# A change to a kernel

A Trainium2 kernel in raw Bass. Each change is traced through the code before it is run; then its result is given, and at the end why.

## The inputs

From the reference program:

~~~python
kernel_name = 'mk_decoder_preln_d1_seqx_r4_f136d1'
~~~

The reference program's inputs, by name, type and shape:

~~~text
x: float32 [4, 512, 256]
ctx_1024: float32 [4, 512, 256]
L0_attn_W_in: float32 [768, 256]
L0_attn_conv_w: float32 [384, 1, 4]
L0_attn_conv_b: float32 [384]
L0_attn_W_g: float32 [768, 384]
L0_attn_b_g: float32 [768]
L0_attn_forget_base: float32 [384]
L0_attn_W_out: float32 [256, 384]
L0_xattn_wq: float32 [256, 256]
L0_xattn_bq: float32 [256]
L0_xattn_wk: float32 [256, 256]
L0_xattn_bk: float32 [256]
L0_xattn_wv: float32 [256, 256]
L0_xattn_bv: float32 [256]
L0_xattn_wo: float32 [256, 256]
L0_xattn_bo: float32 [256]
L0_xattn_pos_bias: float32 [512, 512]
L0_xattn_gamma: float32 [256]
L0_xattn_beta: float32 [256]
L0_xattn_w1: float32 [256, 1024]
L0_xattn_b1: float32 [1024]
L0_xattn_w2: float32 [1024, 256]
L0_xattn_b2: float32 [256]
L0_ffn_wqkv: float32 [2, 256, 1536]
L0_ffn_q_scale: float32 [2, 64]
L0_ffn_k_scale: float32 [2, 64]
L0_ffn_wo: float32 [2, 512, 256]
L0_ffn_ln_g: float32 [2, 256]
L0_ffn_ln_b: float32 [2, 256]
L0_ffn_w1: float32 [2, 256, 1364]
L0_ffn_b1: float32 [2, 1364]
L0_ffn_w2: float32 [2, 682, 256]
L0_ffn_b2: float32 [2, 256]
~~~

## The kernel

This version passes the check below. Parts that the changes do not touch are left out, as marked.

~~~python
from contextlib import ExitStack
import concourse.bass as bass
from concourse import mybir
F32 = mybir.dt.float32
F32R = mybir.dt.float32r
ALU = mybir.AluOpType
ACT = mybir.ActivationFunctionType
AX_X = mybir.AxisListType.X
P = 128
NB, T, D = 4, 512, 256
TT = T // P
NT = NB * TT
# ... lines 13 to 18 left out
LAYERS, HEADS, DH = 2, 8, 64
INNER = HEADS * DH
# ... lines 21 to 25 left out
WM_PIECE = 356
WM_QUARTER = WM_PIECES * WM_PIECE
# ... lines 28 to 45 left out
def build(nc, x, ctx_in, cols_in, rows_in, w_in, w_gate, w_out, wq, wk, wv, wo_x, pos_bias,
          w1_x, w2_x, lcols_in, qk_scale, rope, wqkv, wo_l, wm_l, out):
    with ExitStack() as ctx:
        def sb(name, shape, dt=F32, stack=ctx):
            return stack.enter_context(nc.sbuf_tensor(name, shape, dt))
        def signals(names):
            return [ctx.enter_context(nc.semaphore(n)) for n in names.split()]
        bank = [ctx.enter_context(nc.psum_tensor(f"bank{i}", [P, 512], F32)) for i in range(8)]
        stream = sb("stream", [P, NT, D])
# ... lines 55 to 66 left out
        inner = sb("inner", [P, NT, D])
# ... lines 68 to 84 left out
        emb = sb("emb", [P, NT, D], stack=st12)
# ... lines 86 to 128 left out
        lrstd = sb("lrstd", [P, 2, TT], stack=st2)
        st2.close()
        st12.close()
        wqkv_hi = sb("wqkv_hi", [P, KD, 3 * INNER], F32R)
        wqkv_lo = sb("wqkv_lo", [P, KD, 3 * INNER], F32R)
        x_hi = sb("x_hi", [P, KD * (T + 1)], F32R)
        x_lo = sb("x_lo", [P, KD * (T + 1)], F32R)
        x_tile = sb("x_tile", [P, 2, D])
        rope_l = sb("rope_l", [P, 4, TT, DH])
        q_t = sb("q_t", [P, KI, P])
        squares = sb("squares", [P, 2, INNER])
        rot = sb("rot", [P, 4, INNER])
        wm_hi = sb("wm_hi", [P, WM_COLS], F32R)
        wm_lo = sb("wm_lo", [P, WM_COLS], F32R)
        q_tok = sb("q_tok", [P, 2, INNER])
        k_tok = sb("k_tok", [P, 2, INNER])
        norms = sb("norms", [P, 3, 2 * HEADS])
        q_rnorm = sb("q_rnorm", [P, 4, HEADS])
        row_max = sb("row_max", [P, 2, HEADS])
        row_bias = sb("row_bias", [P, 2, HEADS])
        row_sum = sb("row_sum", [P, 2, HEADS])
        row_rsum = sb("row_rsum", [P, HEADS])
        v_tok = sb("v_tok", [P, TT, INNER])
        w1_last_hi = sb("w1_last_hi", [P, KD, G_LAST + HLAST], F32R)
        w1_last_lo = sb("w1_last_lo", [P, KD, G_LAST + HLAST], F32R)
        last_hi = sb("last_hi", [P, T], F32R)
# ... lines 155 to 160 stand in the diff
        o_t = sb("o_t", [P, KI, P], stack=st_att)
        k_t = sb("k_t", [P, KI, T], stack=st_att)
        scores = sb("scores", [P, 2, 2, 2 * P], stack=st_att)
        probs = sb("probs", [P, 2, 2, 2 * P], stack=st_att)
        probs_t = sb("probs_t", [P, 2, 4, P], stack=st_att)
        st_att.close()
        hidden = sb("hidden", [P, 2, T])
        hidden_hi = sb("hidden_hi", [P, KH - 1, T], F32R)
        hidden_lo = sb("hidden_lo", [P, KH - 1, T], F32R)
        (x0_in, xr_in, col_in, w1s_in, wg_in, wor_in, aft_in, ctx_sem, pos_in, mlp_in, rows_sem) = signals(
            "x0_in xr_in col_in w1s_in wg_in wor_in aft_in ctx_sem pos_in mlp_in rows_sem")
        (pool_ready, fb_step, fb_vec, ready_consts) = signals("pool_ready fb_step fb_vec ready_consts")
        (n_stats, n_aggr, n_eps, n_rstd, n_norm) = signals("n_stats n_aggr n_eps n_rstd n_norm")
        (a_tp, a_tp_out, a_full, a_thf, a_th, a_gelu, a_exp, a_sq, a_beta, a_tap0, a_tap, a_conv,
         a_xs0, a_xs, a_scan, a_gh, a_o, a_res) = signals(
            "a_tp a_tp_out a_full a_thf a_th a_gelu a_exp a_sq a_beta a_tap0 a_tap a_conv "
            "a_xs0 a_xs a_scan a_gh a_o a_res")
        (e_band, e_max, e_neg, e_exp, e_tp, e_tp_out) = signals("e_band e_max e_neg e_exp e_tp e_tp_out")
        (b_emb, b_embo, b_tp, b_tp_out, b_full, b_kmax, b_kbias, b_ek, b_ekv, b_eq, b_tk, b_tk_out, b_aft, b_den,
         b_rec, b_y, b_o, b_mix, b_ta, b_ta_out, b_relu, b_f1, b_ab2, b_f2, b_sum, b_x2, b_res) = signals(
            "b_emb b_embo b_tp b_tp_out b_full b_kmax b_kbias b_ek b_ekv b_eq b_tk b_tk_out b_aft b_den b_rec "
            "b_y b_o b_mix b_ta b_ta_out b_relu b_f1 b_ab2 b_f2 b_sum b_x2 b_res")
        (l_stats, l_aggr, l_eps, l_rstd, l_mid, a_out, l_out) = signals(
            "l_stats l_aggr l_eps l_rstd l_mid a_out l_out")
        (c_zero, c_tab, c_xs, c_xt, c_xt_out, c_p, c_sq, c_v, c_ss, c_clip, c_rn, c_rq, c_rope, c_add,
         c_kn, c_t, c_kt, c_qt, c_qk, c_tt, c_nb, c_ex, c_pt, c_pt_out, c_pv, c_ri, c_rb, c_rt, c_rt_out, c_ot_out,
         c_wo, c_res) = signals(
            "c_zero c_tab c_xs c_xt c_xt_out c_p c_sq c_v c_ss c_clip c_rn c_rq c_rope c_add c_kn c_t "
            "c_kt c_qt c_qk c_tt c_nb c_ex c_pt c_pt_out c_pv c_ri c_rb c_rt c_rt_out c_ot_out c_wo c_res")
        (d_shift, d_stats, d_aggr, d_eps, d_rstd, d_norm, d_tp, d_tp_out, d_w1, d_gelu, d_act, d_w2, d_res0) = signals(
            "d_shift d_stats d_aggr d_eps d_rstd d_norm d_tp d_tp_out d_w1 d_gelu d_act d_w2 d_res0")
        (rope_in, wqkv_in, wo_in, wm_in, wq_hi, wq_lo, wm_copied, wm_split, c_xt_lo, d_full, d_in_hi, d_in_lo,
# ... lines 193 to 199 stand in the diff
        w_raw = inner[:, :, :].rearrange("p n d -> p (n d)")
        C_ZERO = 2
        tiles = lambda b: bass.ts(b, TT) if not isinstance(b, int) else slice(b * TT, (b + 1) * TT)
        block = ctx.enter_context(nc.Block())
        xv = x.rearrange("b (t p) d -> p (b t) d", p=P)
        ov = out.rearrange("b (t p) d -> p (b t) d", p=P)
        cv = ctx_in.rearrange("b (t p) d -> p (b t) d", p=P)
        def wait_alone(engine, sem, value):
            engine.wait_ge(sem, value)
            if not isinstance(value, int):
                engine.nop(nofuse=True)
        @block.sync
        def _(sp):
            sp.dma_start(stream[:, 0:TT, :], xv[:, 0:TT, :]).then_inc(x0_in, 16)
            sp.dma_start(cols[:, :], cols_in).then_inc(col_in, 16)
            sp.dma_start(w_raw[:, 0:WIN_COLS], w_in.rearrange("p k n -> p (k n)")).then_inc(w1s_in, 16)
            sp.dma_start(w_raw[:, WIN_COLS:WIN_COLS + WG_COLS], w_gate.rearrange("p k n -> p (k n)"))\
                .then_inc(wg_in, 16)
            sp.dma_start(stream[:, TT:NT, :], xv[:, TT:NT, :]).then_inc(xr_in, 16)
            sp.dma_start(w_out_sb[:, :, :], w_out).then_inc(wor_in, 16)
            sp.dma_start(ew[:, :, :], pos_bias).then_inc(pos_in, 16)
            sp.dma_start(rows[:, :, :], rows_in).then_inc(rows_sem, 16)
            sp.dma_start(w_o[:, :, :], wo_x).then_inc(aft_in, 16)
            sp.dma_start(w_2[:, :, :], w2_x).then_inc(mlp_in, 16)
            sp.dma_start(lcols[:, :, :], lcols_in).then_inc(rope_in, 16)
            sp.wait_ge(win_lo, 2 * KD)
            sp.wait_ge(wg_split, KR)
            for i, src in enumerate((wq, wk, wv)):
                sp.dma_start(w_raw[:, i * KD * D:(i + 1) * KD * D], src.rearrange("p k n -> p (k n)"))\
                    .then_inc(wx_in, 16)
            sp.dma_start(w_raw[:, 3 * KD * D:3 * KD * D + KD * FH], w1_x.rearrange("p k n -> p (k n)"))\
                .then_inc(wx_in, 16)
            sp.wait_ge(a_full, 12 * (NB - 1) + 2 * KR)
            sp.dma_start(emb[:, 0:NT - TT, :], cv[:, 0:NT - TT, :]).then_inc(ctx_sem, 16)
            sp.wait_ge(a_full, 12 * NB)
            sp.dma_start(emb[:, NT - TT:NT, :], cv[:, NT - TT:NT, :]).then_inc(ctx_last, 16)
            def load_att(l):
                sp.dma_start(w_stage[:, :], wqkv[l].rearrange("p k n -> p (k n)")).then_inc(wqkv_in, 16)
                if l:
                    sp.wait_ge(c_wo, l * NT)
                sp.dma_start(wo_sb[:, :, :], wo_l[l]).then_inc(wo_in, 16)
            def load_mlp(l, b):
                sp.dma_start(w_stage[:, 0:WM_QUARTER], wm_l[l, :, b * WM_QUARTER:(b + 1) * WM_QUARTER])\
# ... lines 243 to 252 stand in the diff
            load_att(0)
            for l in range(LAYERS):
                sp.wait_ge(wq_lo, 2 * 3 * (l + 1))
                for b in range(NB):
                    if b:
# ... lines 258 to 267 stand in the diff
                sp.dma_start(ov[:, b * TT:(b + 1) * TT, :], stream[:, b * TT:(b + 1) * TT, :]).then_inc(out_sem, 16)
            sp.wait_ge(out_sem, 16 * NB)
        @block.gpsimd
        def _(pool):
            pool.memset(ident[:, :], 0.0).then_inc(pool_ready, 1)
            pool.memset(minus_half[:, :], -0.5).then_inc(pool_ready, 1)
            pool.memset(raw[:, :, 0:TAPS - 1], 0.0).then_inc(pool_ready, 1)
            pool.memset(mask[:, :], 0.0).then_inc(pool_ready, 1)
            pool.memset(quarter[:, :], 0.25 * (1.0 + BETA_EPS)).then_inc(pool_ready, 1)
            pool.wait_ge(pool_ready, 5)
            pool.affine_select(out=ident[:, :], in_=ident[:, :], compare_op=ALU.not_equal, fill=1.0, base=0,
                               pattern=[[-1, P]], channel_multiplier=1).then_inc(ready_consts, 1)
            pool.affine_select(out=mask[:, :], in_=mask[:, :], compare_op=ALU.is_ge, fill=NEG, base=P,
                               pattern=[[-1, 2 * P]], channel_multiplier=1).then_inc(pool_ready, 1)
            pool.wait_ge(pool_ready, 6)
            pool.affine_select(out=mask[:, :], in_=mask[:, :], compare_op=ALU.is_ge, fill=NEG, base=0,
                               pattern=[[1, 2 * P]], channel_multiplier=-1).then_inc(ready_consts, 1)
            def rstd_of(n):
                wait_alone(pool, n_aggr, 4 * n + 4)
                pool.tensor_scalar(var_eps[:, :], mean_var[:, :, 1], 1.0, LN_EPS, ALU.mult, ALU.add)\
                    .then_inc(n_eps, 1)
                pool.wait_ge(n_eps, n + 1)
                pool.tensor_tensor(rstd[:, :], var_eps[:, :], minus_half[:, 0:TT], ALU.pow).then_inc(n_rstd, 1)
            def round_conv(b):
                for j in range(KR):
                    wait_alone(pool, a_conv, 3 * b + j + 1)
# ... lines 294 to 304 left out
            for n, (step, ch) in enumerate(((P, 1), (-P, -1))):
# ... lines 306 to 310 left out
            with pool.Fori(0, NB - 2) as b:
# ... lines 312 to 341 left out
            for i, (hi, lo) in enumerate(pieces):
                pool.tensor_scalar(hi, raw_piece(i, hi), 1.0, 0.0, ALU.mult, ALU.add).then_inc(wx_hi, 1)
            for i, (hi, lo) in enumerate(pieces[:3]):
# ... lines 345 to 353 left out
            for i, (hi, lo) in enumerate(pieces[3:]):
# ... lines 355 to 357 left out
            def finish(b, nxt, norm2):
# ... lines 359 to 362 left out
                if nxt:
                    rstd_affine(2 * b + 2, 0 if norm2 else 1)
                add_out(b)
                if nxt:
                    add_b2(b + 1)
                rstd_of(2 * b + NB + 3 if norm2 else b + 2 * NB)
            with pool.Fori(0, NB - 2) as b:
                finish(b, True, True)
            finish(NB - 2, True, False)
            def copy_tile(n, tile, par, batch_done):
# ... lines 373 to 375 left out
                pool.tensor_copy(x_tile[:, par, :], inner[:, tile, :]).then_inc(c_xs, 1)
            def rotate(n, par):
                for i, dst in enumerate((q_tok, k_tok)):
                    pool.wait_ge(c_rope, 6 * n + 3 * i + 3)
                    if not (isinstance(n, int) and n < 2):
                        pool.wait_ge(c_t, 2 * n - 2)
                    pool.tensor_tensor(dst[:, par, :], rot[:, 2 * i, :], rot[:, 2 * i + 1, :], ALU.add)\
                        .then_inc(c_add, 1)
            def spread_sums(n):
                pool.wait_ge(c_rt, n)
                wait_alone(pool, c_ri, n + 1)
                pool.tensor_copy(rsum_heads[:, :, :], row_rsum[:, :].unsqueeze(2).to_broadcast([P, HEADS, DH]))\
                    .then_inc(c_rb, 1)
            def rnorm(n, w):
                pool.wait_ge(c_ss, n + 1)
                if not (isinstance(n, int) and n == 0):
                    wait_alone(pool, c_kn, n)
                pool.tensor_scalar(norms[:, 1, :], norms[:, 0, :], 1e-24, 1.0, ALU.max, ALU.mult).then_inc(c_clip, 1)
                pool.wait_ge(c_clip, n + 1)
                pool.tensor_tensor(norms[:, 2, :], norms[:, 1, :], minus_half[:, :], ALU.pow).then_inc(c_rn, 1)
                wait_alone(pool, c_rn, n + 1)
                pool.tensor_scalar(q_rnorm[:, w, :], norms[:, 2, 0:HEADS], QK_SCALE, 0.0, ALU.mult, ALU.add)\
                    .then_inc(c_rq, 1)
            def split_mlp_weights(l, b, piece):
                m = l * NB + b
                src = w_stage[:, piece * WM_PIECE:(piece + 1) * WM_PIECE]
                dst = bass.ds(b * WM_QUARTER + piece * WM_PIECE, WM_PIECE)
                wait_alone(pool, wm_in, 16 * m + 16)
                pool.tensor_copy(wm_hi[:, dst], src).then_inc(wm_copied, 1)
# ... lines 405 to 410 stand in the diff
                    cols_of = src[:, 0:W1_COLS].bitcast(F32).rearrange("p (k n) -> p k n", k=KD)
                    pool.tensor_copy(dst[:, :, 0:HLAST], cols_of[:, :, HFULL:HID]).then_inc(w1_last, 1)
                    pool.tensor_copy(dst[:, :, G_LAST:G_LAST + HLAST], cols_of[:, :, HID + HFULL:2 * HID])\
                        .then_inc(w1_last, 1)
            def window(n, t, w, l, b, two, three):
                if three:
                    copy_tile(n + 3, t + 3, (w + 3) % 2, l * NB + b + 1 if w == 0 else l * NB + b + 2)
                if two:
                    rotate(n + 2, w % 2)
                elif w == 2:
                    mlp_rstd(l * NB)
                spread_sums(n)
                if two:
                    rnorm(n + 2, (w + 2) % TT)
                if w:
                    split_mlp_weights(l, b, w - 1)
            def mlp_rstd(m):
                wait_alone(pool, d_aggr, 4 * m + 4)
                pool.tensor_scalar(var_eps[:, :], mean_var[:, :, 1], 1.0, LN_EPS, ALU.mult, ALU.add)\
                    .then_inc(d_eps, 1)
                pool.wait_ge(d_eps, m + 1)
                pool.tensor_tensor(rstd[:, :], var_eps[:, :], minus_half[:, 0:TT], ALU.pow).then_inc(d_rstd, 1)
            pool.wait_ge(b_ta, KD * NB)
            pool.memset(x_hi[:, T:T + 1].bitcast(F32), 0.0).then_inc(c_zero, 1)
            pool.memset(x_lo[:, T:T + 1].bitcast(F32), 0.0).then_inc(c_zero, 1)
            copy_tile(0, 0, 0, 1)
            copy_tile(1, 1, 1, 1)
            rotate(0, 0)
            rnorm(0, 0)
            copy_tile(2, 2, 0, 1)
            rstd_affine(2 * NB - 1, 1)
            add_out(NB - 1)
            rotate(1, 1)
            rstd_of(3 * NB - 1)
            rnorm(1, 1)
            pool.wait_ge(c_rq, 2)
            for dst in (w1_last_hi[:, :, HLAST:G_LAST], w1_last_lo[:, :, HLAST:G_LAST], last_lo[:, :], last_hi[:, :]):
                pool.memset(dst.bitcast(F32), 0.0).then_inc(c_zero, 1)
            pool.wait_ge(c_zero, C_ZERO + 4)
            pool.memset(last_hi[32:64, :].bitcast(F32), 1.0).then_inc(c_zero, 1)
            pool.wait_ge(c_zero, C_ZERO + 5)
            pool.memset(shifted[0:1, 0, :], 0.0).then_inc(c_zero, 1)
            wait_alone(pool, c_zero, C_ZERO + 6)
            for l in range(LAYERS):
                n0 = l * NT
                window(n0, 0, 0, l, 0, True, True)
                with pool.Fori(0, NB - 1) as b:
                    for w in range(1, TT):
                        window(n0 + b * TT + w, b * TT + w, w, l, b, True, True)
# ... lines 460 to 465 stand in the diff
                if l < LAYERS - 1:
                    for w in range(3):
                        copy_tile(n0 + NT + w, w, w % 2, (l + 1) * NB + 1)
                    for w in range(2):
                        rotate(n0 + NT + w, w)
                        rnorm(n0 + NT + w, w)
            for b in range(NB):
                pool.wait_ge(b_res, NB * LAYERS + b + 1)
                pool.tensor_tensor(stream[:, tiles(b), :], stream[:, tiles(b), :], inner[:, tiles(b), :], ALU.add)\
                    .then_inc(out_sum, 1)
        @block.vector
        def _(dve):
            def norm_stats(n, b):
                for t in range(TT):
                    dve.bn_stats(stats[:, t, 0:6], stream[:, b * TT + t, :]).then_inc(n_stats, 1)
                for t in range(TT):
                    wait_alone(dve, n_stats, 4 * n + t + 1)
                    dve.bn_aggr(mean_var[:, t, :], stats[:, t, 0:6]).then_inc(n_aggr, 1)
            def norm_apply(n, b, to_inner):
                dve.wait_ge(n_rstd, n + 1)
                for t in range(TT):
                    dst = inner[:, b * TT + t, :] if to_inner else normed[:, t, :]
                    ins = dve.tensor_scalar(dst, stream[:, b * TT + t, :], mean_var[:, t, 0:1],
                                            rstd[:, t:t + 1], ALU.subtract, ALU.mult)
                    if not to_inner:
# ... lines 491 to 586 left out
            def lstat(i, s, src, done, of):
                for t in range(TT):
                    dve.wait_ge(done, of + t // 2 + 1)
                    dve.bn_stats(lstats[:, s, t, :], src[:, t, :]).then_inc(l_stats, 1)
# ... lines 591 to 593 left out
            def norm_affine(i, s, src, dst, order, done):
                for t in range(TT):
                    dve.wait_ge(l_aggr, 4 * i + t + 1)
                    dve.scalar_tensor_tensor(src[:, t, :], src[:, t, :], lmv[:, s, t, 0:1], rows[:, R_GAMMA, :],
                                             ALU.subtract, ALU.mult).then_inc(l_mid, 1)
                dve.wait_ge(l_rstd, i + 1)
                for t in range(TT):
                    dve.wait_ge(l_mid, 4 * order + t + 1)
                    dve.scalar_tensor_tensor(dst[:, t, :], src[:, t, :], lrstd[:, s, t:t + 1], rows[:, R_BETA, :],
# ... lines 603 to 623 left out
            for i, (half, k) in enumerate(((h, k) for h in (1, 0) for k in range(KD))):
# ... lines 625 to 660 left out
            with dve.Fori(1, NB - 2) as b:
# ... lines 662 to 714 left out
            with dve.Fori(0, NB - 2) as b:
                mixing(b, True)
            mixing(NB - 2, False)
            def tables(l):
                for i in range(4):
                    s = qk_scale_sb[:, l, i // 2, :].unsqueeze(1)
                    src = rope_sb[:, i, :, :]
                    dst = rope_l[:, i, :, :]
                    if i % 2:
                        for lo, other in ((0, DH // 2), (DH // 2, 0)):
                            dve.tensor_tensor(dst[:, :, lo:lo + DH // 2], src[:, :, lo:lo + DH // 2],
                                              s[:, :, other:other + DH // 2].to_broadcast([P, TT, DH // 2]),
                                              ALU.mult).then_inc(c_tab, 1)
                    else:
                        dve.tensor_tensor(dst, src, s.to_broadcast([P, TT, DH]), ALU.mult).then_inc(c_tab, 1)
            def rope_products(n, w, i):
                src = bank[i][:, :].rearrange("p (h d) -> p h d", d=DH)
# ... lines 732 to 735 left out
                dve.tensor_tensor(rot[:, 2 * i, :].rearrange("p (h d) -> p h d", d=DH), src, cos, ALU.mult)\
                    .then_inc(c_rope, 1)
                rotated = rot[:, 2 * i + 1, :].rearrange("p (h d) -> p h d", d=DH)
                for lo, other in ((0, DH // 2), (DH // 2, 0)):
                    sin = rope_l[:, 2 * i + 1, w:w + 1, lo:lo + DH // 2].to_broadcast([P, HEADS, DH // 2])
                    dve.tensor_tensor(rotated[:, :, lo:lo + DH // 2], src[:, :, other:other + DH // 2], sin,
                                      ALU.mult).then_inc(c_rope, 1)
            def sum_squares(n):
                dve.wait_ge(c_sq, 2 * n + 2)
                dve.wait_ge(c_clip, n)
                dve.tensor_reduce(norms[:, 0, :], squares[:, :, :].rearrange("p i (h d) -> p (i h) d", d=DH), AX_X,
                                  ALU.add).then_inc(c_ss, 1)
            def norm_keys(n, par):
                dve.wait_ge(c_add, 2 * n + 2)
                dve.wait_ge(c_rn, n + 1)
                k = k_tok[:, par, :].rearrange("p (h d) -> p h d", d=DH)
# ... lines 752 to 777 left out
                dve.tensor_tensor(o_t[:, :, :].rearrange("p c t -> p (c t)"), bank[3][:, :], rsum_t[:, :], ALU.mult)\
                    .then_inc(c_ot_out, 1)
            def att_residual(n, tile):
                dve.wait_ge(c_wo, n + 1)
                dve.tensor_tensor(inner[:, tile, :], inner[:, tile, :], bank[2][:, 0:D], ALU.add).then_inc(c_res, 1)
            def window(n, t, w, l, prev, one, two, three):
                masked(n, w, 0)
                masked(n, w, 1)
                if two:
                    rope_products(n + 2, (w + 2) % TT, 0)
                elif w == 2:
                    mlp_aggr(l * NB)
                if prev:
                    normalise(n - 1)
                if one:
                    norm_keys(n + 1, (w + 1) % 2)
                masked(n, w, 2)
                masked(n, w, 3)
                if prev:
                    att_residual(n - 1, t - 1)
                if two:
                    rope_products(n + 2, (w + 2) % TT, 1)
                invert_sums(n, w)
                if two:
                    sum_squares(n + 2)
                if three:
# ... lines 804 to 812 stand in the diff
                dve.wait_ge(c_xt_out, n + 1)
                columns = slice(w * P, (w + 1) * P)
                dve.tensor_tensor(x_lo[:, :].rearrange("p (c t) -> p c t", t=T + 1)[:, :, columns],
# ... lines 816 to 834 stand in the diff
                for c in range(KD):
                    dve.wait_ge(d_in_hi, 2 * m + c + 1)
                    dve.tensor_tensor(t_lo[:, c, :], h_t[:, c, :], t_hi[:, c, :].bitcast(F32), ALU.subtract)\
                        .then_inc(d_in_lo, 1)
            def split_qkv(l, i):
                for k in range(KD):
                    part = slice(i * INNER, (i + 1) * INNER)
                    dve.wait_ge(wq_hi, 6 * l + 2 * i + k + 1)
                    dve.tensor_tensor(wqkv_lo[:, k, part], w_stage[:, :].rearrange("p (k n) -> p k n", k=KD)[:, k, part],
                                      wqkv_hi[:, k, part].bitcast(F32), ALU.subtract).then_inc(wq_lo, 1)
            def ahead(l, step):
                n0 = l * NT
                if step == 0:
                    tables(l)
                elif step == 1:
                    split_qkv(l, 0)
                elif step == 2:
                    for w in range(2):
                        x_low(n0 + w, w, bank[w][:, 0:D])
                    split_qkv(l, 1)
                elif step == 3:
                    split_qkv(l, 2)
                elif step == 4:
                    dve.wait_ge(c_tab, 6 * l + 6)
                    rope_products(n0, 0, 0)
                elif step == 5:
                    rope_products(n0, 0, 1)
                    sum_squares(n0)
                elif step == 6:
                    norm_keys(n0, 0)
                    rope_products(n0 + 1, 1, 0)
                elif step == 7:
                    rope_products(n0 + 1, 1, 1)
# ... lines 868 to 874 stand in the diff
                    dve.wait_ge(d_hi, KH * m + j + 1)
                    dve.tensor_tensor(lo[0:r, :], hidden[0:r, j % 2, :], hi[0:r, :].bitcast(F32), ALU.subtract)\
                        .then_inc(d_act, 1)
                for j in range(KH):
                    r = P if j < KH - 1 else HLAST
                    up = bank[5 - 2 * (j % 2)] if j < KH - 1 else bank[2]
                    dve.wait_ge(d_w1, W1_GROUPS * m + (2 * j + 2 if j < KH - 1 else W1_GROUPS))
                    dve.wait_ge(d_gelu, KH * m + j + 1)
                    dve.scalar_tensor_tensor(hidden[0:r, j % 2, :], up[0:r, :],
                                             lcols[0:r, l, L_B1A + j:L_B1A + j + 1], hidden[0:r, j % 2, :], ALU.add,
                                             ALU.mult).then_inc(d_full, 1)
                    if j:
# ... lines 887 to 900 stand in the diff
                    ahead(l + 1, 5)
                for h in range(2):
                    if h and not nxt and l < LAYERS - 1:
                        ahead(l + 1, 6)
                    dve.wait_ge(d_w2, TT * m + 2 * h + 2)
                    s = inner[:, bass.ds(b * TT + 2 * h, 2), :]
                    dve.tensor_tensor(s, s, bank[6 + h][:, :].rearrange("p (t d) -> p t d", t=2), ALU.add)\
                        .then_inc((d_res0, b_res)[h], 1)
            dve.wait_ge(rope_in, 48)
            dve.tensor_copy(lcols[G_LAST:G_LAST + HLAST, :, L_B1G + KH - 1:L_B1G + KH],
                            lcols[0:HLAST, :, L_B1G + KH - 1:L_B1G + KH]).then_inc(last_bias, 1)
            dve.wait_ge(b_ta, KD * NB)
            for step in range(4):
                ahead(0, step)
            dve.wait_ge(b_ab2, NB)
            ahead(0, 4)
            add_mlp(NB - 1, 0)
            ahead(0, 5)
            add_mlp(NB - 1, 1)
            lstat(2 * NB - 1, 1, a_b2, b_sum, 2 * NB - 2)
            ahead(0, 6)
            dve.wait_ge(b_x2, NB - 1)
            norm_affine(2 * NB - 1, 1, a_b2, mixed_out, 2 * NB - 1, l_out)
            for l in range(LAYERS):
                n0 = l * NT
                ahead(l, 7)
                if l == 0:
                    dve.wait_ge(c_zero, C_ZERO)
                ahead(l, 8)
                if l == 0:
                    dve.wait_ge(b_x2, NB)
                    norm_stats(3 * NB - 1, NB - 1)
                if l == 0:
                    norm_apply(3 * NB - 1, NB - 1, True)
                window(n0, 0, 0, l, False, True, True, True)
                with dve.Fori(0, NB - 1) as b:
                    for w in range(1, TT + 1):
                        window(n0 + b * TT + w, b * TT + w, w % TT, l, True, True, True, True)
                for w in range(1, TT):
# ... lines 940 to 948 stand in the diff
                for c in range(KD):
                    act.wait_ge(a_tp, 2 * b + c + 1)
                    act.activation(t_hi[:, c, :], bank[c][:, :], ACT.Copy).then_inc(a_tp_out, 1)
            def taps(b):
                for j in range(KR):
                    src = bank[2 + j % 4]
                    act.wait_ge(a_full, 12 * b + j + 1)
                    act.activation(raw[:, j, TAPS - 1:TAPS - 1 + T], src[:, :], ACT.Copy)
                    act.activation(conv[:, j, :], src[:, :], ACT.Identity,
                                   bias=cols[:, C_CONVB + j:C_CONVB + j + 1],
                                   scale=cols[:, C_CONVW + TAPS * j + TAPS - 1:C_CONVW + TAPS * j + TAPS])\
                        .then_inc(a_tap0, 1)
            def gelu_gate(b):
                for j in range(KR):
                    act.wait_ge(a_full, 12 * b + KR + j + 1)
                    act.activation(gate_act[:, b % 2, j, :], bank[2 + (KR + j) % 4][:, :], ACT.Gelu).then_inc(a_gelu, 1)
            act.wait_ge(w1s_in, 16)
            for half in (1, 0):
                for k in range(KD):
                    part = slice(half * RH, (half + 1) * RH)
                    act.activation(w_in_hi[:, k, part], w_raw[:, 0:WIN_COLS].rearrange("p (k n) -> p k n", k=KD)[:, k, part],
                                   ACT.Copy).then_inc(win_hi, 1)
                if half:
                    transposed_out(0)
            act.wait_ge(col_in, 16)
# ... lines 974 to 982 left out
            def gates(b, nxt):
                act.wait_ge(a_scan, 3 * b)
                for j in range(KR):
# ... lines 986 to 994 left out
                    if j == 1 and nxt:
# ... lines 996 to 1003 left out
            with act.Fori(0, NB - 1) as b:
# ... lines 1005 to 1031 left out
            def by_token(b):
                for i, dst in enumerate((ek_tok, ek_tok, ekv_tok, ekv_tok)):
                    h = i % 2
                    act.wait_ge(b_tk, 4 * b + i + 1)
                    act.activation(dst[:, 2 * h:2 * h + 2, :],
# ... lines 1037 to 1064 left out
            with act.Fori(0, NB - 2) as b:
# ... lines 1066 to 1069 left out
            def x_transposed(n, w, src):
                act.wait_ge(c_xt, n + 1)
                act.activation(x_hi[:, :].rearrange("p (c t) -> p c t", t=T + 1)[:, :, w * P:(w + 1) * P],
                               src.rearrange("p (c t) -> p c t", t=P), ACT.Copy)\
                    .then_inc(c_xt_out, 1)
            def square(n, i):
                act.wait_ge(c_p, 3 * n + i + 1)
                act.wait_ge(c_ss, n)
                act.activation(squares[:, i, :], bank[i][:, :], ACT.Square).then_inc(c_sq, 1)
# ... lines 1079 to 1137 left out
                probs_transposed(n, w, 2)
                if two:
                    values(n + 2, (w + 2) % TT)
                probs_transposed(n, w, 3)
                if not one:
                    mlp_rounded(l * NB)
            def mlp_scaled(m, l):
                for c in range(KD):
                    act.wait_ge(d_tp, 2 * m + c + 1)
                    act.activation(h_t[:, c, :], bank[c][:, :], ACT.Identity, bias=lcols[:, l, L_B + c:L_B + c + 1],
                                   scale=lcols[:, l, L_G + c:L_G + c + 1]).then_inc(d_tp_out, 1)
            def mlp_rounded(m):
                for c in range(KD):
                    act.wait_ge(d_tp_out, 2 * m + c + 1)
                    act.activation(t_hi[:, c, :], h_t[:, c, :], ACT.Copy).then_inc(d_in_hi, 1)
            def round_qkv(l, i):
                act.wait_ge(wqkv_in, 16 * l + 16)
                for k in range(KD):
                    part = slice(i * INNER, (i + 1) * INNER)
                    act.activation(wqkv_hi[:, k, part], w_stage[:, :].rearrange("p (k n) -> p k n", k=KD)[:, k, part],
                                   ACT.Copy).then_inc(wq_hi, 1)
            def ahead(l, step):
                n0 = l * NT
                if step < 3:
                    round_qkv(l, step)
                    if step == 1:
# ... lines 1164 to 1169 stand in the diff
                    square(n0 + 1, 0)
                    square(n0 + 1, 1)
                    values(n0 + 1, 1)
                else:
                    keys(n0, 0)
                    queries(n0)
                    x_transposed(n0 + 2, 2, bank[1][:, 0:D])
            def mlp(m, l, nxt):
                for j in range(KH):
                    r = P if j < KH - 1 else HLAST
                    act.wait_ge(d_w1, W1_GROUPS * m + 2 * j + 1)
                    if j >= 2:
                        act.wait_ge(d_act, KH * m + j - 1)
                    g0 = 0 if j < KH - 1 else G_LAST
                    act.activation(hidden[0:r, j % 2, :], bank[4 - 2 * (j % 2)][g0:g0 + r, :], ACT.Gelu,
                                   bias=lcols[g0:g0 + r, l, L_B1G + j:L_B1G + j + 1]).then_inc(d_gelu, 1)
                    hi = hidden_hi[:, j, :] if j < KH - 1 else last_hi
                    act.wait_ge(d_full, KH * m + j + 1)
                    act.activation(hi[0:r, :], hidden[0:r, j % 2, :], ACT.Copy).then_inc(d_hi, 1)
                    if not nxt and l < LAYERS - 1 and j != 3:
                        ahead(l + 1, (0, 1, 2, None, 3, 4)[j])
                if nxt:
                    mlp_scaled(m + 1, l)
                    mlp_rounded(m + 1)
                elif l < LAYERS - 1:
                    ahead(l + 1, 5)
# ... lines 1196 to 1199 left out
            act.wait_ge(last_bias, 1)
            for l in range(LAYERS):
                n0 = l * NT
                ahead(l, 6)
                window(n0, 0, l, False, True, True, True)
                with act.Fori(0, NB - 1) as b:
                    for w in range(1, TT + 1):
                        window(n0 + b * TT + w, w % TT, l, True, True, True, True)
                for w in range(1, TT):
                    window(n0 + NT - TT + w, w, l, True, w < 3, w < 2, False)
                sums_transposed(n0 + NT - 1)
                with act.Fori(0, NB - 1) as b:
                    mlp(l * NB + b, l, True)
                mlp(l * NB + NB - 1, l, False)
        @block.tensor
        def _(pe):
            def product(out, terms, first=True, last=True):
                for i, (stationary, moving) in enumerate(terms):
# ... lines 1218 to 1244 left out
            def gates(b, nxt):
                for j in range(KR):
# ... lines 1247 to 1265 left out
                    if j == 1 and nxt:
# ... lines 1267 to 1284 left out
            with pe.Fori(1, NB - 1) as b:
# ... lines 1286 to 1321 left out
            def keys_by_token(b):
                for i in range(4):
                    src, h = (ek, ekv)[i // 2], i % 2
# ... lines 1325 to 1329 left out
                    for t in range(2):
                        for m in range(KD):
                            ins = pe.transpose(bank[2 + (2 + i) % 4][:, (2 * t + m) * P:(2 * t + m + 1) * P],
                                               src[:, m, (2 * h + t) * P:(2 * h + t + 1) * P], ident[:, :])
                    ins.then_inc(b_tk, 1)
            def mix_tokens(b):
                for m in range(KD):
                    for i, src in enumerate((ek_tok, ekv_tok)):
                        if m == 0:
                            pe.wait_ge(b_tk_out, 4 * b + 2 * i + 2)
                        for j in range(TT):
                            ins = pe.matmul(bank[2 + (2 * m + i + 2) % 4][:, :], src[:, j, m * P:(m + 1) * P],
# ... lines 1342 to 1363 left out
            def mlp_up_x(b, nxt):
                pe.wait_ge(b_ta_lo, 2 * b + 2)
                for c in range(KF):
                    if c >= 4:
                        pe.wait_ge(b_relu, KF * b + c - 3)
                    elif nxt and c < 2:
# ... lines 1370 to 1415 left out
            with pe.Fori(0, NB - 2) as b:
                mixing(b, True)
            mixing(NB - 2, False)
            def transpose_x(n, par, dst, free):
# ... lines 1420 to 1422 left out
                for c in range(KD):
                    ins = pe.transpose(dst[:, c * P:(c + 1) * P], x_tile[:, par, c * P:(c + 1) * P], ident[:, :])
# ... lines 1425 to 1437 left out
            def transpose_k(n, par, free):
# ... lines 1439 to 1441 left out
                for c in range(KI):
                    ins = pe.transpose(bank[2][:, c * P:(c + 1) * P], k_tok[:, par, c * P:(c + 1) * P], ident[:, :])
                ins.then_inc(c_t, 1)
            def transpose_q(n, par):
                pe.wait_ge(c_kt, n + 1)
                for c in range(KI):
                    ins = pe.transpose(bank[2][:, c * P:(c + 1) * P], q_tok[:, par, c * P:(c + 1) * P], ident[:, :])
# ... lines 1449 to 1499 left out
            def window(n, w, l, prev, one, two, three):
# ... lines 1501 to 1517 left out
                else:
                    pe.wait_ge(c_v, NT * (l + 1))
                    pe.wait_ge(c_rope, 6 * NT * (l + 1))
# ... lines 1521 to 1529 left out
            def transpose_mlp(m):
                pe.wait_ge(d_norm, 8 * m + 8)
# ... lines 1532 to 1539 left out
            def mlp_up(m, j):
# ... lines 1541 to 1548 left out
                for g, c0 in enumerate((HID, 0)):
# ... lines 1550 to 1566 left out
            def ahead(l, step):
                n0 = l * NT
# ... lines 1569 to 1582 left out
            def mlp(m, l, nxt):
                also = not nxt and l < LAYERS - 1
                for j in range(KH):
                    if j == 1:
                        pe.wait_ge(c_res, NT * (l + 1))
                    mlp_up(m, j)
                    if also and j in (1, 4, 5):
                        ahead(l + 1, (1, 4, 5).index(j))
                for t in range(TT):
                    mlp_down(m, t)
                    if nxt and t == 1:
                        transpose_mlp(m + 1)
                    if also:
                        ahead(l + 1, 3 + t)
# ... lines 1597 to 1606 left out
            for l in range(LAYERS):
                n0 = l * NT
# ... lines 1609 to 1615 left out
                with pe.Fori(0, NB - 1) as b:
                    for w in range(1, TT + 1):
                        window(n0 + b * TT + w, w % TT, l, True, True, True, True)
                for w in range(1, TT):
                    window(n0 + NT - TT + w, w, l, True, w < 3, w < 2, False)
                transpose_sums(n0 + NT - 1, True)
                weigh_values(n0 + NT - 1, TT - 1, 1)
                project_o(n0 + NT - 1)
                pe.wait_ge(wm_split, WM_PIECES * NB * (l + 1))
                pe.wait_ge(w1_last, 4 * (l + 1))
                pe.wait_ge(c_pt_out, 4 * NT * (l + 1))
                with pe.Fori(0, NB - 1) as b:
                    mlp(l * NB + b, l, True)
                mlp(l * NB + NB - 1, l, False)
# ... lines 1630 to 1694 left out
~~~

## The check

Each version is built for the chip and then run in the instruction-level simulator with its race detector on. The run must end, and the outputs must be finite and agree with the reference within bounds. A version can fail by a data race, a semaphore race, a deadlock, NaN or inf, wrong values, a read of memory that it has not written, or a refusal by the build. The simulator fills memory that was never written with NaN and refuses most reads of bytes that still belong to an earlier tile.

## Change 1, to the kernel above

~~~diff
--- before.py
+++ after.py
@@ -155,6 +155,7 @@
         last_lo = sb("last_lo", [P, T], F32R)
         shifted = sb("shifted", [P, TT, P])
         h_t = sb("h_t", [P, KD, T])
+        shifts = (shifted, squares[:, 0, :].rearrange("p (t c) -> p t c", c=P))
         st_att = ExitStack()
         rsum_heads = sb("rsum_heads", [P, HEADS, DH], stack=st_att)
         rsum_t = sb("rsum_t", [P, INNER], stack=st_att)
@@ -193,7 +194,7 @@
          d_hi) = signals(
             "rope_in wqkv_in wo_in wm_in wq_hi wq_lo wm_copied wm_split c_xt_lo d_full d_in_hi d_in_lo d_hi")
         (out_sum, out_sem) = signals("out_sum out_sem")
-        (last_bias, w1_last) = signals("last_bias w1_last")
+        (last_bias, w1_last, d_zero) = signals("last_bias w1_last d_zero")
         (win_hi, win_lo, wg_hi, wg_split, wx_in, wx_hi, wx_lo, ctx_last, a_tp_lo, a_conv_hi, a_conv_lo, b_tp_lo,
          b_ta_lo) = signals(
             "win_hi win_lo wg_hi wg_split wx_in wx_hi wx_lo ctx_last a_tp_lo a_conv_hi a_conv_lo b_tp_lo b_ta_lo")
@@ -243,10 +244,14 @@
                     .then_inc(wm_in, 16)
             def shift(l, b):
                 m = l * NB + b
+                dst = shifts[b % 2]
                 sp.wait_ge(c_res, l * NT + b * TT + TT)
-                sp.wait_ge(d_norm, 8 * m)
-                sp.dma_start(shifted[1:P, :, :], inner[0:P - 1, b * TT:(b + 1) * TT, P:D]).then_inc(d_shift, 16)
-                sp.dma_start(shifted[0:1, 1:TT, :], inner[P - 1:P, b * TT:(b + 1) * TT - 1, P:D]).then_inc(d_shift, 16)
+                if b == 1:
+                    sp.wait_ge(c_ss, NT * (l + 1))
+                if m >= 2:
+                    sp.wait_ge(d_norm, 8 * m - 8)
+                sp.dma_start(dst[1:P, :, :], inner[0:P - 1, b * TT:(b + 1) * TT, P:D]).then_inc(d_shift, 16)
+                sp.dma_start(dst[0:1, 1:TT, :], inner[P - 1:P, b * TT:(b + 1) * TT - 1, P:D]).then_inc(d_shift, 16)
             sp.wait_ge(a_o, 2 * NB)
             sp.dma_start(rope_sb[:, :, :, :], rope).then_inc(rope_in, 16)
             sp.dma_start(qk_scale_sb[:, :, :, :], qk_scale).then_inc(rope_in, 16)
@@ -258,10 +263,11 @@
                         sp.wait_ge(wm_split, WM_PIECES * (l * NB + b))
                     load_mlp(l, b)
                 shift(l, 0)
+                shift(l, 1)
                 if l < LAYERS - 1:
                     sp.wait_ge(wm_split, WM_PIECES * NB * (l + 1))
                     load_att(l + 1)
-                for b in range(1, NB):
+                for b in range(2, NB):
                     shift(l, b)
             for b in range(NB):
                 sp.wait_ge(out_sum, b + 1)
@@ -405,6 +411,9 @@
                 pool.wait_ge(wm_copied, WM_PIECES * m + piece + 1)
                 pool.tensor_tensor(wm_lo[:, dst], src, wm_hi[:, dst].bitcast(F32), ALU.subtract)\
                     .then_inc(wm_split, 1)
+            def zero_first(l):
+                pool.wait_ge(c_ss, NT * (l + 1))
+                pool.memset(shifts[1][0:1, 0, :], 0.0).then_inc(d_zero, 1)
             def last_columns(l):
                 pool.wait_ge(wm_split, WM_PIECES * NB * (l + 1))
                 for dst, src in ((w1_last_hi, wm_hi), (w1_last_lo, wm_lo)):
@@ -460,6 +469,7 @@
                     window(n0 + b * TT + TT, b * TT + TT, 0, l, b + 1, True, True)
                 for w in range(1, TT):
                     window(n0 + (NB - 1) * TT + w, (NB - 1) * TT + w, w, l, NB - 1, w < 2, False)
+                zero_first(l)
                 last_columns(l)
                 with pool.Fori(0, NB - 1) as b:
                     mlp_rstd(l * NB + b + 1)
@@ -804,9 +814,9 @@
                     x_low(n + 3, (w + 3) % TT, bank[1][:, 0:D])
                 elif w == 1:
                     for i in range(TT):
-                        mlp_stats(l * NB, 0, i)
+                        mlp_stats(l * NB, 0, i, 0)
                 elif w == 2:
-                    mlp_norm(l * NB, 0)
+                    mlp_norm(l * NB, 0, 0)
                 else:
                     input_low(l * NB)
             def x_low(n, w, src):
@@ -816,19 +826,19 @@
                                   src.rearrange("p (c t) -> p c t", t=P),
                                   x_hi[:, :].bitcast(F32).rearrange("p (c t) -> p c t", t=T + 1)[:, :, columns],
                                   ALU.subtract).then_inc(c_xt_lo, 1)
-            def mlp_stats(m, b, t):
+            def mlp_stats(m, b, t, par):
                 dve.wait_ge(d_shift, 32 * m + 32)
-                for i, src in enumerate((inner[:, b * TT + t, 0:P], shifted[:, t, :])):
+                for i, src in enumerate((inner[:, b * TT + t, 0:P], shifts[par][:, t, :])):
                     dve.bn_stats(stats[:, t, 6 * i:6 * i + 6], src).then_inc(d_stats, 1)
             def mlp_aggr(m):
                 for t in range(TT):
                     wait_alone(dve, d_stats, 8 * m + 2 * t + 2)
                     dve.bn_aggr(mean_var[:, t, :], stats[:, t, :]).then_inc(d_aggr, 1)
-            def mlp_norm(m, b):
+            def mlp_norm(m, b, par):
                 dve.wait_ge(d_rstd, m + 1)
                 dve.wait_ge(d_tp, 2 * m)
                 for t in range(TT):
-                    for i, src in enumerate((inner[:, b * TT + t, 0:P], shifted[:, t, :])):
+                    for i, src in enumerate((inner[:, b * TT + t, 0:P], shifts[par][:, t, :])):
                         dve.tensor_scalar(normed[:, t, i * P:(i + 1) * P], src, mean_var[:, t, 0:1],
                                           rstd[:, t:t + 1], ALU.subtract, ALU.mult).then_inc(d_norm, 1)
             def input_low(m):
@@ -868,7 +878,7 @@
                     sum_squares(n0 + 1)
                 else:
                     x_low(n0 + 2, 2, bank[1][:, 0:D])
-            def mlp(m, b, l, nxt):
+            def mlp(m, b, l, nxt, par):
                 def low(j):
                     r = P if j < KH - 1 else HLAST
                     hi, lo = (hidden_hi[:, j, :], hidden_lo[:, j, :]) if j < KH - 1 else (last_hi, last_lo)
@@ -887,14 +897,14 @@
                         low(j - 1)
                     if nxt:
                         if j < TT:
-                            mlp_stats(m + 1, b + 1, j)
+                            mlp_stats(m + 1, b + 1, j, par)
                         if j == TT:
                             mlp_aggr(m + 1)
                     elif l < LAYERS - 1 and j < 4:
                         ahead(l + 1, j)
                 low(KH - 1)
                 if nxt:
-                    mlp_norm(m + 1, b + 1)
+                    mlp_norm(m + 1, b + 1, par)
                     input_low(m + 1)
                 elif l < LAYERS - 1:
                     ahead(l + 1, 4)
@@ -940,9 +950,9 @@
                     window(n0 + NT - TT + w, NT - TT + w, w, l, True, w < 3, w < 2, False)
                 normalise(n0 + NT - 1)
                 att_residual(n0 + NT - 1, NT - 1)
-                with dve.Fori(0, NB - 1) as b:
-                    mlp(l * NB + b, b, l, True)
-                mlp(l * NB + NB - 1, NB - 1, l, False)
+                dve.wait_ge(d_zero, l + 1)
+                for b in range(NB):
+                    mlp(l * NB + b, b, l, b < NB - 1, (b + 1) % 2)
         @block.scalar
         def _(act):
             def transposed_out(b):
@@ -1164,6 +1174,8 @@
                         for w in range(2):
                             x_transposed(n0 + w, w, bank[w][:, 0:D])
                 elif step < 5:
+                    if l:
+                        act.wait_ge(d_norm, 8 * NB * l)
                     square(n0, step - 3)
                 elif step == 5:
                     values(n0, 0)
~~~

### Trace

1. The diff, hunk by hunk.
 - Allocation: `shifts` pairs `shifted` with `squares[:, 0, :]` viewed as [P, 4, 128]. No new space is taken.
 - Signals: `d_zero` is new.
 - SP `shift`: the destination is `shifts[b % 2]`. The old wait `d_norm >= 8 * m` becomes `8 * m - 8` for m >= 2, and b == 1 also waits on `c_ss`. `d_shift` is still incremented by both DMAs.
 - SP loop: `shift(l, 1)` is issued directly after `shift(l, 0)`, ahead of `load_att(l + 1)`.
 - Pool: `zero_first` clears row 0, tile 0 of the second buffer.
 - DVE: `mlp_stats`, `mlp_norm` and `mlp` take a parity. The `Fori` becomes a Python loop, preceded by a wait on `d_zero`.
 - ACT `ahead`: waits on `d_norm` before `square` when l is nonzero.

2. Shapes and parity. `squares` is [P, 2, 512], so its half is 4 x 128, the shape of `shifted`. With NB = 4, m = 4l + b has the parity of b. In `mlp` for b = 0 the call is `mlp_stats(m + 1, b + 1, j, par)` with par = (0 + 1) % 2 = 1, which is the buffer `shift(l, 1)` fills. b = 1 gives par 0 for batch 2, and b = 2 gives par 1 for batch 3. The calls in the windows use 0 for batch 0. Every reader names its writer's buffer.

3. Can `squares` still be in use when the DMA or memset lands? The last attention tile of layer 0 is n = 15. `sum_squares(15)` runs in DVE `window` for n = 13 (`two` holds as w = 1 < 2) and raises `c_ss` to 16. It waited on `c_sq`, so both squares are written and then read. `shift(0, 1)` waits `c_ss >= 16` and `zero_first` waits for the same value; layer 1 waits for 32. That wait orders both after the attention use.

4. Can ACT overwrite the buffer for layer 1 too early? `square(n0, 0)` is step 3, reached in `mlp` at j = 4 of m = 3. It first waits `d_norm >= 8 * NB * l` = 32, which needs the eight normalisations of m = 0 to 3 each. Batch 3 is the last reader of the second buffer, so this closes. Step 5's squares follow on the same ACT queue behind that wait.

5. Row 0, tile 0. The DMAs write `dst[1:P, :, :]` and `dst[0:1, 1:TT, :]`; the memset writes `[0:1, 0, :]`, so the bytes are disjoint. DVE waits `d_zero >= l + 1` before `mlp(l * NB, ...)`, ahead of the first read of parity 1. Nothing later in the layer writes that piece until ACT's next squares, which step 4 places after the reads. `shifted[0:1, 0, :]` keeps its old memset.

6. Reuse of a buffer. `shift` for m = 2 waits `d_norm >= 8`, so batch 0's reads of `shifted` are finished. m = 3 waits 16, m = 4 waits 24, m = 5 waits 32 together with `c_ss >= 32`. Each covers m - 2, the previous owner. The write-after-read hazard is covered in every trip.

7. Deadlock? SP in layer 0 waits `c_res >= 8` and `c_ss >= 16` before `load_att(1)`. Neither depends on that load: the DVE windows supply them. `zero_first` waits only for `c_ss`. Batch 0's norm needs `d_shift >= 32`, given by `shift(0, 0)`, issued before any wait on `c_ss`. No cycle shows in the printed lines.

8. What does `d_shift` now mean? Each `shift` adds 32 from two DMAs, and `mlp_stats` does `dve.wait_ge(d_shift, 32 * m + 32)`. In the old code, shift m + 1 was held by `sp.wait_ge(d_norm, 8 * (m + 1))`. `mlp_norm(m)` comes after `mlp_stats(m)` has met 32m + 32, so no DMA of the next shift could add to the count while that wait was open.

9. With the new waits, take m = 0. `shift(0, 0)` waits for `c_res` >= 4. `shift(0, 1)` then waits for `c_res >= 8` and `c_ss >= 16`. Is either produced after a wait for `d_shift >= 32`? `c_res` comes from `att_residual` of tiles 4 to 7, which reads no shifted data. `c_ss` = 16 comes from `sum_squares(15)`, and in DVE `window` w = 1 that line precedes the `elif w == 1` branch calling `mlp_stats(l * NB, 0, i, 0)`. So SP may issue shift 1 before DVE has passed its wait for 32, with nothing having observed the completion of shift 0.

10. Does the issue order on SP save it? All four DMAs are on one queue and one semaphore. The Trainium skill's DMA page says completion is not FIFO per issuing engine. It warns that two DMAs in flight on one semaphore let the later one's early engine completions fill the count, and asks for one semaphore per in-flight slot. The partition counts differ as well: 127-partition DMAs use few engines (k = 1 on HWDGE), and the sequencer writes the remaining 15 at once. With shift 1's increments available, 32 can be reached while shift 0's large copy is incomplete.

11. Is this only the first trip? For m = 2, SP waits `d_norm >= 8`, which batch 0's norm gives. Shift 1's completion is observed only by `mlp_stats(1)` waiting for 64, inside `mlp(0)`, which follows that norm. Shift 2 can therefore add to `d_shift` while the wait for 64 is open. m = 3 against the wait for 96 is alike. The new `d_zero` wait says nothing about DMA completion.

12. Consequence for data: if the wait at 32 is met by shift 1, `bn_stats` reads `shifted` without an order against shift 0's write. The root is the shared count, so the fault is a semaphore fault on that wait. In time, shift 0 probably lands well ahead, so the values may be right; the fault lies in the ordering, which a race detector checks.

13. Remaining places: the `inner` source tiles of batch b are rewritten only by `mlp` for that batch, behind its stats wait, so they depend on the same `d_shift` count. `bass.ds(b * TT + 2 * h, 2)` with an integer b is an ordinary slice, and `wait_alone` with integers drops only the nop.

14. Weighing: buffer reuse, zero row, parity and progress all close. The double-issued shifts on one `d_shift` do not close, and they recur for m = 0, 1 and 2 in each layer. The forecast is a semaphore race at `mlp_stats`' wait on `d_shift`. The remaining doubt is whether the checker treats same-queue DMAs as ordered in their increments.

Verdict before the run: it fails with a semaphore race (chance of passing: 12 in 100).

### Result

The version failed with a semaphore race.

~~~text
SemaphoreRace: SP (I-91) increments semaphore 210:d_shift from 32 to 48 and is not ordered after DVE (I-2768)'s wait for it >= 32, which can be met by SP (I-87) (incremented it to 16), SP (I-88) (incremented it to 32) and also by SP (I-88) (incremented it to 32) and this update: on hardware the wait may pass after either.
~~~

## Trying a fix

Steps 8 to 11 found it. The DVE wait for `d_shift` >= 32 counts I-87 (to 16) and I-88 (to 32); I-91, the first DMA of `shift(0, 1)`, raises 32 to 48. SP must observe shift m's 32 before issuing shift m + 1. One wait in `shift` does that for every trip.

~~~diff
--- before.py
+++ after.py
@@ -247,4 +247,5 @@
                 dst = shifts[b % 2]
                 sp.wait_ge(c_res, l * NT + b * TT + TT)
+                sp.wait_ge(d_shift, 32 * m)
                 if b == 1:
                     sp.wait_ge(c_ss, NT * (l + 1))
~~~

SP now passes 32 * m only when all earlier shifts have landed, so each new increment is ordered after those that DVE's wait for 32 * m counts. The second buffer can still be filled before the first is normalised. The wait depends only on DMAs already issued, so it adds no cycle, semaphore or space. What remains is a fault hidden behind this one, such as the reuse of `squares`; its printed waits appear to close. Chance of passing: 89 in 100.

The patched version passed the check.

The run confirms that the added wait closes the race; the patched version was not run on a chip. It cures the fault. "SP must observe shift m's 32" is too strong: a semaphore for each buffer would also do. Given up is having two shifts in flight together, and SP holds its later loads until the earlier shift has landed; filling ahead of the norms stays. The same line serves the waits for 64 and 96.

## Why change 1 failed

The rule, from the message and the Trainium skill's DMA page: increments that a wait does not count must be ordered after that wait or after the increments it counted, because a DMA's partial completions can otherwise fill the count. The old `sp.wait_ge(d_norm, 8 * m)` gave the first order, and the new `d_shift` wait gives the second.

A chip could be harmed (not run): that page has a 127-partition HWDGE DMA use one of the 16 DMA engines, with the issuing sequencer writing the other 15 increments at once, so the count can be reached before shift 0's data lands.

The trace in hindsight. The forecast was right. Step 9 decided it, by placing `sum_squares(15)` before the DVE wait; step 10 supplied the rule.

A false statement stands in step 13: the `inner` tiles "are rewritten only by `mlp` for that batch". `att_residual` also writes `inner[:, tile, :]`, in layer 1 too, though later on DVE, so nothing follows from it.

Step 12's "probably lands well ahead" is a guess that no run shows. The result settles step 14's doubt: two SP DMAs issued in turn are not taken as ordered in their increments. Step 11's same fault at the waits for 64 and 96 is not in the message.

To carry over. When a change lets a second DMA be issued before the first one's wait has passed, check whether both increment the same semaphore. If they do, and that wait does not count the second's increments, order them after that wait or after the increments that it counts, for example by having the issuer wait for the first DMA's full count before it issues the second. Or give each buffer its own semaphore, and keep the same order between two fills of one buffer.
